# A change to a kernel

A Trainium2 kernel in Tile. Each change is traced through the code before it is run; then its result is given, and at the end why.

## The inputs

The reference program's inputs, by name, type and shape:

~~~text
x: float32 [12500, 256]
src: int32 [200000]
dst: int32 [200000]
L0_gnn_W_pre: float32 [256, 256]
L0_gnn_b_pre: float32 [256]
L0_gnn_W1: float32 [256, 256]
L0_gnn_b1: float32 [256]
L0_gnn_W2: float32 [256, 256]
L0_gnn_b2: float32 [256]
L0_gnn_W_post: float32 [256, 256]
L0_gnn_b_post: float32 [256]
L1_gnn_weight: float32 [256, 256]
L1_gnn_attn_l: float32 [4, 64]
L1_gnn_attn_r: float32 [4, 64]
~~~

## The kernel

This version passes the check below. Parts that the changes do not touch are left out, as marked.

~~~python
from contextlib import ExitStack
import concourse.bass as bass
import concourse.tile as tile
from concourse import mybir
from concourse._compat import with_exitstack
from concourse.masks import make_identity
F32 = mybir.dt.float32
BF16 = mybir.dt.bfloat16
I32 = mybir.dt.int32
AF = mybir.ActivationFunctionType
ALU = mybir.AluOpType
AX = mybir.AxisListType
PSUM = bass.MemoryType.PSUM
DRAM = bass.MemoryType.DRAM
P = 128
EPS = 1e-5
SLOPE = 0.01
NOWHERE = 1 << 20
def general_path(
    ctx: ExitStack,
# ... lines 21 to 26 left out
    w1: bass.AP,
# ... lines 28 to 36 left out
):
    nc = tc.nc
    N, D = x.shape
    (E,) = src.shape
    H, C = attn_l.shape
    KC = D // P
    WT = 2
    WN = WT * P
    NW = -(-N // WN)
    NT = NW * WT
    ET = -(-E // P)
    EG = -(-ET // P)
# ... lines 49 to 51 left out
    const = ctx.enter_context(tc.tile_pool(name="const", bufs=1))
    work = ctx.enter_context(tc.tile_pool(name="work", bufs=2))
    psum = ctx.enter_context(tc.tile_pool(name="psum", bufs=2, space=PSUM))
    dram = ctx.enter_context(tc.tile_pool(name="dram", bufs=1, space=DRAM))
# ... lines 56 to 61 left out
    nc.gpsimd.iota(iota_n, pattern=[[1, WN]], base=0, channel_multiplier=0,
                   allow_small_or_imprecise_dtypes=True)
    eps = const.tile([P, 1], F32, name="eps")
    nc.vector.memset(eps, EPS)
    src_t = const.tile([P, EG * P], I32, name="src_t")
    dst_t = const.tile([P, EG * P], F32, name="dst_t")
    dst_i = const.tile([P, NT], I32, name="dst_i")
    al_i = const.tile([P, NT], I32, name="al_i")
    dinv = const.tile([P, NT], F32, name="dinv")
    bounds = const.tile([1, 2, NW], I32, name="bounds")
    rows = const.tile([P, NT, D], F32, name="rows")
# ... lines 73 to 80 left out
    with tc.tile_pool(name="prep", bufs=1) as prep:
        full = E // (P * P)
        whole, rest = divmod(E - full * P * P, P)
        def load_edges(e, pad, name):
            t = prep.tile([P, EG, P], I32, name=name)
# ... lines 86 to 96 left out
        dst_r = load_edges(dst, NOWHERE, "dst_r")
# ... lines 98 to 101 left out
        wa = load_w(w1, "wa")
        dst_f = prep.tile([P, EG, P], F32, name="dst_f")
        nc.vector.tensor_copy(dst_f, dst_r)
        src_f = prep.tile([P, EG, P], F32, name="src_f")
        nc.scalar.activation(src_f, src_r, AF.Copy)
        for g0 in range(0, EG, 4):
            g1 = min(g0 + 4, EG)
            for f, t in ((dst_f, dst_t), (src_f, src_t)):
# ... lines 110 to 115 left out
        nc.vector.tensor_scalar(al_i, src_t[:, :NT], float(DA // H), float(D // H),
                                op0=ALU.mult, op1=ALU.add)
# ... lines 118 to 120 left out
        nc.vector.scalar_tensor_tensor(real, dst_f, float(NOWHERE), dst_f,
                                       op0=ALU.is_lt, op1=ALU.mult)
# ... lines 123 to 125 left out
        nc.gpsimd.iota(lo, pattern=[[0, EG], [WN, NW]], base=0, channel_multiplier=0,
                       allow_small_or_imprecise_dtypes=True)
        number = prep.tile([P, EG, NW], F32, name="number")
        nc.gpsimd.iota(number, pattern=[[P, EG], [0, NW]], base=0, channel_multiplier=1,
                       allow_small_or_imprecise_dtypes=True)
        may = prep.tile([P, EG, NW], F32, name="may")
        nc.vector.tensor_tensor(may, t_max[:, :, None].to_broadcast([P, EG, NW]), lo, ALU.is_ge)
        nc.vector.tensor_scalar(lo, lo, float(WN - 1), None, op0=ALU.add)
        below = prep.tile([P, EG, NW], F32, name="below")
        nc.vector.tensor_tensor(below, t_min[:, :, None].to_broadcast([P, EG, NW]), lo, ALU.is_le)
        nc.vector.tensor_mul(may, may, below)
        ends = prep.tile([P, EG, NW], F32, name="ends")
        nc.vector.scalar_tensor_tensor(ends, number, 1.0, may, op0=ALU.add, op1=ALU.mult)
        nc.vector.scalar_tensor_tensor(number, number, -float(NOWHERE), may,
                                       op0=ALU.add, op1=ALU.mult)
# ... lines 141 to 148 left out
        nc.vector.tensor_scalar(col[:, 0:1], col[:, 0:1], float(NOWHERE), None, op0=ALU.add)
# ... lines 150 to 154 left out
    with tc.tile_pool(name="deg", bufs=1) as deg:
        whole_i = deg.tile([P, EG * P], I32, name="whole_i")
        nc.vector.tensor_copy(whole_i, dst_t)
        part_i = deg.tile([P, EG * P], I32, name="part_i")
        place = deg.tile([P, EG * P], BF16, name="place")
        tile_of = deg.tile([P, EG * P], BF16, name="tile_of")
        nc.vector.tensor_scalar(part_i, whole_i, P - 1, None, op0=ALU.bitwise_and)
# ... lines 162 to 165 left out
        iota_b = deg.tile([P, P], BF16, name="iota_b")
# ... lines 167 to 169 left out
        for t0 in range(0, ET, B):
            n = min(B, ET - t0)
            hot_p = deg.tile([P, B, P], BF16, name="hot_p", bufs=2)
            hot_t = deg.tile([P, B, NT], BF16, name="hot_t", bufs=2)
            for v, hot, m in ((place, hot_p, P), (tile_of, hot_t, NT)):
                nc.vector.tensor_tensor(hot[:, :n, :],
                                        v[:, t0:t0 + n, None].to_broadcast([P, n, m]),
                                        iota_b[:, None, :m].to_broadcast([P, n, m]), ALU.is_equal)
# ... lines 178 to 180 left out
        root = deg.tile([P, NT], F32, name="root")
        nc.scalar.activation(root, count, AF.Sqrt, bias=1.0)
        nc.vector.reciprocal(dinv, root)
    def load_x(w, name):
        t = work.tile([P, WT, D], F32, name=name, bufs=3)
        n0, n1 = w * WN, min((w + 1) * WN, N)
        k, r = divmod(n1 - n0, P)
        if k < WT:
            nc.vector.memset(t[:, k:, :], 0.0)
        if k:
            nc.sync.dma_start(t[:, :k, :],
                              x[n0:n0 + k * P, :].rearrange("(c p) d -> p c d", p=P))
        if r:
            nc.sync.dma_start(t[:r, k, :], x[n0 + k * P:n1, :])
        return t
    def normed(v):
        stats = work.tile([P, WT, 6], F32, name="stats")
        mv = work.tile([P, WT, 2], F32, name="mv")
        for c in range(WT):
            nc.vector.bn_stats(stats[:, c, :], v[:, c, :])
            nc.vector.bn_aggr(mv[:, c, :], stats[:, c, :])
        dev = work.tile([P, WT], F32, name="dev")
        nc.scalar.activation(dev, mv[:, :, 1], AF.Sqrt, bias=eps)
        nc.vector.reciprocal(dev, dev)
        h = work.tile([P, WT, D], F32, name="h")
        for c in range(WT):
            nc.vector.tensor_scalar(h[:, c, :], v[:, c, :], mv[:, c, 0:1], dev[:, c:c + 1],
                                    op0=ALU.subtract, op1=ALU.mult)
# ... lines 209 to 221 left out
    def to_table(ht, w_sb, w, table):
        for c in range(WT):
# ... lines 224 to 226 left out
            nc.vector.tensor_scalar(rows[:, t, :], po, dinv[:, t:t + 1], None, op0=ALU.mult)
        nc.gpsimd.dma_start(table[w * WN:(w + 1) * WN, :].rearrange("(c p) d -> p c d", p=P),
                            rows[:, w * WT:(w + 1) * WT, :])
    def add_edges(table):
        with tc.tile_pool(name="edges", bufs=2) as ep:
            for w in range(NW):
# ... lines 233 to 237 left out
                with tc.For_i(first, end, U) as t:
                    to = ep.tile([P, U], F32, name="to")
                    nc.vector.tensor_scalar(to, dst_t[:, bass.ds(t, U)], float(-w * WN), None,
                                            op0=ALU.add)
                    frm = ep.tile([P, U], I32, name="frm")
                    nc.vector.tensor_copy(frm, src_t[:, bass.ds(t, U)])
                    acc = [psum.tile([P, D], F32, name=f"acc{c}", bufs=1) for c in range(WT)]
                    for j in range(U):
# ... lines 246 to 249 left out
                        hot = ep.tile([P, WN], F32, name="hot", bufs=4)
                        nc.vector.tensor_scalar(hot, iota_n, to[:, j:j + 1], None,
                                                op0=ALU.is_equal)
                        for c in range(WT):
                            nc.tensor.matmul(acc[c], hot[:, c * P:(c + 1) * P], got,
                                             start=(j == 0), stop=(j == U - 1))
                    for c in range(WT):
                        r = rows[:, w * WT + c, :]
                        nc.vector.tensor_add(r, r, acc[c])
    def received(w, bias):
        h = work.tile([P, WT, D], F32, name="h")
        for c in range(WT):
            t = w * WT + c
            nc.vector.scalar_tensor_tensor(h[:, c, :], rows[:, t, :], dinv[:, t:t + 1], bias,
                                           op0=ALU.mult, op1=ALU.add)
        return h
    for w in range(NW):
        ht = relu_turned(normed(load_x(w, "xt")))
# ... lines 268 to 273 left out
        for m in range(KC):
            nc.scalar.activation(h1[:, m, :], pm[:, m, :], AF.Identity, bias=bp[:, m:m + 1])
# ... lines 276 to 283 left out
    for i, a in enumerate((attn_l, attn_r)):
        ar = load_row(a.rearrange("h c -> (h c)"), f"attn{i}")
        for k in range(KC):
            prod = work.tile([P, H, C], F32, name="prod")
            nc.vector.tensor_mul(prod.rearrange("p h c -> p (h c)"), wg[:, k, :D], ar)
            nc.vector.tensor_reduce(wg[:, k, D + i * H:D + (i + 1) * H], prod, AX.X, ALU.add)
# ... lines 290 to 293 left out
    for w in range(NW):
        xb = load_x(w, "xt")
        for c in range(WT):
            nc.gpsimd.tensor_tensor(xb[:, c, :], xb[:, c, :], bor, ALU.add)
        ht = relu_turned(received(w, b2r))
        for c in range(WT):
            po = psum.tile([P, D], F32, name="po")
            times(ht, wo, c, po)
            nc.vector.tensor_add(rows[:, w * WT + c, :], po, xb[:, c, :])
        ht = relu_turned(normed(rows[:, w * WT:(w + 1) * WT, :]))
        got = work.tile([P, WT, DA], F32, name="xa")
        for c in range(WT):
            pm = psum.tile([P, DA], F32, name="pm")
            times(ht, wg, c, pm)
            nc.scalar.activation(got[:, c, :], pm, AF.Copy)
        nc.sync.dma_start(table3[w * WN:(w + 1) * WN, :].rearrange("(c p) d -> p c d", p=P), got)
    G = 7
    left = table3[:].rearrange("n (a h) -> (n a) h", h=H)
    with tc.tile_pool(name="att", bufs=2) as ap:
        for t0 in range(0, NT, G):
# ... lines 314 to 325 left out
            nc.vector.scalar_tensor_tensor(s[:, :g, :], s[:, :g, :], SLOPE, s[:, :g, :],
                                           op0=ALU.mult, op1=ALU.max)
            m = ap.tile([P, G], F32, name="m")
            nc.vector.tensor_reduce(m[:, :g], s[:, :g, :], AX.X, ALU.max)
            nc.vector.tensor_sub(s[:, :g, :], s[:, :g, :],
                                 m[:, :g, None].to_broadcast([P, g, H]))
            nc.scalar.activation(s[:, :g, :], s[:, :g, :], AF.Exp)
            nc.vector.tensor_reduce(m[:, :g], s[:, :g, :], AX.X, ALU.add)
            nc.vector.reciprocal(m[:, :g], m[:, :g])
            nc.vector.tensor_mul(s[:, :g, :], s[:, :g, :],
                                 m[:, :g, None].to_broadcast([P, g, H]))
            res = ap.tile([P, G, D], F32, name="res", bufs=3)
            for j in range(g):
                part = ap.tile([P, H, C], F32, name="part")
                nc.vector.tensor_mul(part, xa[:, j, :D].rearrange("p (h c) -> p h c", h=H),
                                     s[:, j, :, None].to_broadcast([P, H, C]))
                mix = ap.tile([P, C], F32, name="mix")
                nc.vector.tensor_reduce(mix, part.rearrange("p h c -> p c h"), AX.X, ALU.add)
                nc.vector.tensor_add(res[:, j, :].rearrange("p (h c) -> p h c", h=H),
                                     rows[:, t0 + j, :].rearrange("p (h c) -> p h c", h=H),
                                     mix[:, None, :].to_broadcast([P, H, C]))
# ... lines 347 to 353 left out
def fast_path(
    ctx: ExitStack,
# ... lines 356 to 362 left out
    w1: bass.AP,
# ... lines 364 to 372 left out
):
    nc = tc.nc
    N, D = x.shape
    (E,) = src.shape
    H, C = attn_l.shape
    KC = D // P
    J = 14
    CE = J * P
    NCH = -(-E // CE)
    NT = -(-N // P)
    assert D == H * C
    M = 112
    LAG = 96
    OFF = 2 * LAG + P
    BW = OFF + P
    D1 = D + 4
    DA = D + 2 * H
    DR = D + H
    G = 7
    NG = NT // G
    assert NG * G == NT
    nj = [min(J, -(-(E - c * CE) // P)) for c in range(NCH)]
    complete = [min(max((M * c - LAG) // P, 0), NT) for c in range(NCH)] + [NT]
    assert NCH <= P and complete[NCH - 1] >= NT - 2
    const = ctx.enter_context(tc.tile_pool(name="fconst", bufs=1))
    dram = ctx.enter_context(tc.tile_pool(name="fdram", bufs=1, space=DRAM))
    table1 = dram.tile([NT * P, D1], F32, name="ftable1")
    table2 = dram.tile([NT * P, D], F32, name="ftable2")
    kept_x = dram.tile([NT * P, D], F32, name="kept_x")
    AC = -(-N // CE)
    XW = (M * (AC - 1) + OFF + P - 1) // P + 1
    assert AC * J == NT and AC * CE <= E and XW < NT
# ... lines 405 to 409 left out
    nc.gpsimd.iota(iota_w, pattern=[[1, P]], base=0, channel_multiplier=0,
                   allow_small_or_imprecise_dtypes=True)
    eps = const.tile([P, 1], F32, name="feps")
    nc.vector.memset(eps, EPS)
    warm = const.tile([P, 1], F32, name="warm")
    nc.scalar.activation(warm, eps, AF.Sqrt)
    src_t = const.tile([P, NCH, J], I32, name="fsrc_t")
    to_t = const.tile([P, NCH, J], F32, name="to_t")
    offs = const.tile([1, NCH], I32, name="offs")
    dinv = const.tile([P, NT], F32, name="fdinv")
    dinv2 = const.tile([P, NT], F32, name="fdinv2")
    root_t = const.tile([NT, P], F32, name="root_t")
    base_b = const.tile([P, NCH], F32, name="base_b")
    row_i = const.tile([P, AC], I32, name="row_i")
    keeps = const.tile([NCH, 2], F32, name="keeps")
    counted = const.tile([1, 1], F32, name="fcounted")
    lane = const.tile([P, 1], F32, name="lane")
    nc.gpsimd.iota(lane, pattern=[[0, 1]], base=0, channel_multiplier=1,
                   allow_small_or_imprecise_dtypes=True)
    wf = const.tile([P, KC, D], F32, name="wf")
    bb = const.tile([2, D], F32, name="bb")
    with tc.tile_pool(name="fprep", bufs=1) as prep:
        LB = 16
        R = 2 * LB
        NL = 2 * LAG + P
        L = 7
        c_of = [0, 28, 56, 84, 105, NCH]
        NPT = len(c_of) - 1
        CP = [c_of[k + 1] - c_of[k] for k in range(NPT)]
        Q = [n // L for n in CP]
        I = J * max(Q)
        BLOCK = 4 * max(CP)
        JB = [min(BLOCK // n, J) for n in CP]
        NA = NT * P // LB
        AW = [(n * M + NL) // LB + 2 for n in CP]
        AW = [n + n % 2 for n in AW]
        assert all(n % L == 0 for n in CP) and M % LB == 0 and max(AW) <= 256
# ... lines 447 to 454 stand in the diff
            for c0, c1 in ((0, some), (some, NCH - 1)):
                nc.sync.dma_start(t[c0:c1, :],
                                  e[c0 * CE:c1 * CE].rearrange("(c e) -> c e", e=CE))
            nc.sync.dma_start(t[NCH - 1:NCH, :last], e[None, (NCH - 1) * CE:])
            return t
        dst_r = load_edges(dst, NOWHERE, "fdst_r")
        wp = prep.tile([P, KC, D], F32, name="fwp")
        nc.scalar.dma_start(wp, w_pre.rearrange("(k p) n -> p k n", p=P))
        wa = prep.tile([P, KC, D], F32, name="fwa")
        nc.scalar.dma_start(wa, w1.rearrange("(k p) n -> p k n", p=P))
        bp = prep.tile([P, KC], F32, name="fbp")
# ... lines 466 to 474 stand in the diff
                nc.gpsimd.memset(xt[:, k:, :], 0.0)
            nc.sync.dma_start(xt[:, :k, :D],
                              x[n0:n0 + k * P, :].rearrange("(c p) d -> p c d", p=P))
            if r:
                nc.sync.dma_start(xt[:r, k, :D], x[n0 + k * P:n1, :])
# ... lines 480 to 486 stand in the diff
        nc.gpsimd.memset(zeros, 0.0)
        slide = prep.tile([P, 2 * I - 1], BF16, name="slide")
        nc.gpsimd.memset(slide, 0.0)
        nc.gpsimd.memset(slide[:, I - 1:I], 1.0)
        iota_r = prep.tile([P, R, BLOCK], BF16, name="iota_r")
        nc.gpsimd.iota(iota_r, pattern=[[1, R], [0, BLOCK]], base=0, channel_multiplier=0,
                       allow_small_or_imprecise_dtypes=True)
        perm = prep.tile([NCH, NPT, max(Q), L], F32, name="perm")
        nc.gpsimd.memset(perm, 0.0)
        for k in range(NPT):
            p = perm[:, k, :Q[k], :]
            nc.gpsimd.affine_select(out=p, in_=p, compare_op=ALU.not_equal, fill=1.0,
                                    base=-c_of[k], pattern=[[-L, Q[k]], [-1, L]],
                                    channel_multiplier=1)
        iota_a = prep.tile([I, L, max(AW)], BF16, name="iota_a")
        nc.gpsimd.iota(iota_a, pattern=[[0, L], [1, max(AW)]], base=0, channel_multiplier=0,
                       allow_small_or_imprecise_dtypes=True)
        sel = prep.tile([2 * R, P // LB, P], F32, name="sel")
        nc.gpsimd.memset(sel, 0.0)
        for r0, base, keep in ((0, 0, [-1, LB - 1]), (R, LB, [1, -LB])):
            s = sel[r0:r0 + R]
            nc.gpsimd.affine_select(out=s, in_=s, compare_op=ALU.not_equal, fill=1.0, base=base,
                                    pattern=[[-LB, P // LB], [1, P]], channel_multiplier=-1)
            nc.gpsimd.affine_select(out=s, in_=s, compare_op=ALU.is_ge, fill=0.0, base=keep[1],
                                    pattern=[[0, P // LB], [0, P]], channel_multiplier=keep[0])
        low_i = prep.tile([NCH, J], I32, name="low_i")
        nc.vector.tensor_scalar(low_i, dst_r.rearrange("c (j e) -> c j e", e=P)[:, :, 0],
# ... lines 514 to 520 stand in the diff
        by_kq = prep.tile([NCH, NPT, max(Q)], F32, name="by_kq")
        nc.vector.tensor_reduce(by_kq, perm, AX.X, ALU.add)
        by_kl = prep.tile([NCH, NPT, L], F32, name="by_kl")
        nc.vector.tensor_reduce(by_kl, perm.rearrange("c k q l -> c k l q"), AX.X, ALU.add)
        low_q = [prep.tile([NCH, J, q], F32, name=f"low_q{k}") for k, q in enumerate(Q)]
        for k, q in enumerate(Q):
            nc.gpsimd.tensor_mul(low_q[k], low[:, :, None].to_broadcast([NCH, J, q]),
# ... lines 528 to 562 stand in the diff
                pt = psum.tile([P, D], F32, name="fw")
                for i in range(KC):
                    nc.tensor.transpose(pt[:, i * P:(i + 1) * P], wp[:, i, k * P:(k + 1) * P],
                                        ident)
                nc.scalar.activation(wpt[:, k, :], pt, AF.Copy)
            for i in range(KC):
                pw = psum.tile([P, D], F32, name="fw")
                for k in range(KC):
                    nc.tensor.matmul(pw, wpt[:, k, i * P:(i + 1) * P], wa[:, k, :],
                                     start=(k == 0), stop=(k == KC - 1))
                nc.scalar.activation(wf[:, i, :], pw, AF.Copy)
            pw = psum.tile([P, D], F32, name="fw")
            for k in range(KC):
                nc.tensor.matmul(pw[:1, :], bp[:, k:k + 1], wa[:, k, :], start=(k == 0),
                                 stop=(k == KC - 1))
            nc.scalar.activation(bb[:1, :], pw[:1, :], AF.Copy)
        with tc.tile_pool(name="fpsum", bufs=2, space=PSUM) as psum, \
                tc.tile_pool(name="cpsum", bufs=1, space=PSUM) as cpsum:
            AB = -(-NA // 512)
            count = [cpsum.tile([R, 512], F32, name=f"count{i}") for i in range(AB)]
            for i in range(AB):
                nc.tensor.matmul(count[i], zeros[:, :R], zeros, start=True, stop=False,
                                 skip_group_check=True)
            def turned(rows, t, copy):
                for j0 in range(0, J, 4):
                    n = min(4, J - j0)
                    pt = psum.tile([P, 4, NCH], F32, name="ft")
                    for j in range(j0, j0 + n):
                        nc.tensor.transpose(pt[:, j - j0, :], rows[:, j * P:(j + 1) * P],
                                            ident[:NCH, :NCH])
                    copy(t[:, j0:j0 + n, :], pt[:, :n, :])
            def by_act(o, i):
                nc.scalar.activation(o, i, AF.Copy)
            turned(near, near_t, by_act)
            a_bf = prep.tile([I, NPT, L], BF16, name="a_bf")
            pa = psum.tile([I, NPT, L], F32, name="ft")
            for k, q in enumerate(Q):
                nc.tensor.matmul(pa[:J * q, k, :], low_q[k].rearrange("c j q -> c (j q)"),
# ... lines 601 to 609 stand in the diff
            def count_block(k, j0):
                m = min(JB[k], J - j0)
                n, q_n, rows = CP[k], Q[k], J * Q[k]
                hot = prep.tile([P, R * BLOCK], BF16, name="hot_r", bufs=2)
                hot = hot[:, :R * m * n].rearrange("p (r j c) -> p r j c", j=m, c=n)
                near = near_t[:, None, j0:j0 + m, c_of[k]:c_of[k + 1]]
                nc.vector.tensor_tensor(
                    hot, near.to_broadcast([P, R, m, n]),
                    iota_r[:, :, :m * n].rearrange("p r (j c) -> p r j c", c=n), ALU.is_equal)
                if j0 == 0:
                    parts[k] = cpsum.tile([I, R, L], F32, name="tiles", bufs=2)[:rows]
                for j in range(m):
                    for q in range(q_n):
                        i = (j0 + j) * q_n + q
                        nc.tensor.matmul(parts[k], slide[:, I - 1 - i:I - 1 - i + rows],
                                         hot[:, :, j, q * L:(q + 1) * L], start=(i == 0),
                                         stop=(i == rows - 1))
            def place(k):
# ... lines 628 to 637 stand in the diff
                    for l in range(L):
                        nc.tensor.matmul(count[i][:, b0 - i * 512:b1 - i * 512], tiles[:, :, l],
                                         hot[:, l, b0 - a0:b1 - a0], start=False, stop=False,
                                         skip_group_check=True)
                w0, w1 = w_of[k], w_of[k + 1]
                nw = w1 - w0
                BQ = P // LB
                cs = prep.tile([2 * R, nw * BQ], F32, name=f"counted{k}")
                if w0 == 0:
                    nc.gpsimd.memset(cs[R:, 0:1], 0.0)
                for r0, a0 in ((0, w0 * BQ), (R, w0 * BQ - 1)):
                    a, end = max(a0, 0), a0 + nw * BQ
                    while a < end:
                        i, o = divmod(a, 512)
                        m = min(end - a, 512 - o)
                        by_act(cs[r0:r0 + R, a - a0:a - a0 + m], count[i][:, o:o + m])
                        a += m
                parts[k] = psum.tile([P, NT], F32, name="fdegs", bufs=1)
                cq = cs.rearrange("r (w q) -> r q w", q=BQ)
# ... lines 657 to 674 stand in the diff
                nc.vector.tensor_mul(sc[:, w0:w1], sc[:, w0:w1], dinv[:, w0:w1])
                nc.vector.scalar_tensor_tensor(nb[:, w0:w1], mv[:, w0:w1, 0], -1.0, sc[:, w0:w1],
                                               op0=ALU.mult, op1=ALU.mult)
                to_scale.extend(range(w0 // G, w1 // G))
            to_scale = []
            def scale(both):
                g = to_scale.pop(0)
                t = xs[g]
                nc.gpsimd.tensor_copy(t[:, :, D], dinv[:, g * G:(g + 1) * G])
                for i in range(G):
                    w = g * G + i
                    h = t[:, i, :D]
                    if both and i % 2:
                        nc.vector.tensor_scalar(h, h, sc[:, w:w + 1], nb[:, w:w + 1],
                                                op0=ALU.mult, op1=ALU.add)
                        nc.vector.tensor_scalar(h, h, 0.0, None, op0=ALU.max)
                    else:
                        nc.scalar.activation(h, h, AF.Relu, bias=nb[:, w:w + 1],
# ... lines 693 to 718 stand in the diff
        nc.tensor.transpose(pk[:, 0, :NCH], off, ident[:NCH, :NCH])
        nc.vector.tensor_copy(offs, pk[:, 0, :NCH])
        some = prep.tile([P, 1], F32, name="degs")
        nc.vector.tensor_reduce(some, deg, AX.X, ALU.add)
        nc.tensor.transpose(pk[:, 1, :], some, ident)
        nc.vector.tensor_reduce(counted, pk[:, 1, :], AX.X, ALU.add)
        nc.vector.tensor_scalar(counted, counted, float(E + NT * P), None, op0=ALU.is_equal)
        wide = prep.tile([NCH, P], F32, name="wide")
        nc.vector.tensor_copy(wide, base.to_broadcast([NCH, P]))
        pb = psum.tile([P, NCH], F32, name="fb")
        nc.tensor.matmul(pb, wide, ident[:NCH, :NCH], start=True, stop=True)
        nc.vector.tensor_copy(base_b, pb)
        nc.vector.tensor_scalar(row_i, base_b[:, :AC], lane, float(XW * P - 1), op0=ALU.add,
                                op1=ALU.min)
        pr = psum.tile([NT, P], F32, name="fr")
        nc.tensor.transpose(pr, root, ident)
        nc.vector.tensor_copy(root_t, pr)
        wpsum.close()
    wb = const.tile([P, KC, D], F32, name="fwb")
    wo = const.tile([P, KC, D], F32, name="fwo")
    b2r = const.tile([1, D], F32, name="fb2r")
    bor = const.tile([1, D], F32, name="fbor")
    wg = const.tile([P, KC, DA], F32, name="fwg")
    def check_chunks(work, psum):
        last = E - (NCH - 1) * CE
        far = work.tile([P, 2, NCH], F32, name="far2", bufs=1)
        nc.vector.tensor_reduce(far[:, 0, :], to_t, AX.X, ALU.min)
        c, (n, r) = NCH - 1, divmod(last, P)
        nc.vector.tensor_reduce(far[:, 1, :c], to_t[:, :c, :], AX.X, ALU.max)
        nc.vector.tensor_reduce(far[:, 1, c:], to_t[:, c, None, :n], AX.X, ALU.max)
        if r:
            nc.vector.tensor_tensor(far[:r, 1, c:], far[:r, 1, c:], to_t[:r, c, n:n + 1], ALU.max)
        pt = psum.tile([P, KC + 1, P], F32, name="fpt", bufs=1)
        for i in range(2):
# ... lines 753 to 756 left out
        nc.vector.tensor_scalar(ends[:, 0:1], ends[:, 0:1], 0.0, None, op0=ALU.is_ge)
        nc.vector.tensor_tensor(ends[:, 1:2], ends[:, 1:2], keeps[:, 1:2], ALU.is_lt)
        nc.vector.tensor_mul(ends[:, 0:1], ends[:, 0:1], ends[:, 1:2])
        nc.vector.tensor_mul(ends[:, 0:1], ends[:, 0:1], keeps[:, 0:1])
        nc.tensor.transpose(pt[:1, 2, :NCH], ends[:, 0:1], ident[:NCH, :NCH])
        kept = work.tile([1, 1], F32, name="n_kept", bufs=1)
        nc.vector.tensor_reduce(kept, pt[:1, 2, :NCH], AX.X, ALU.add)
        nc.vector.tensor_add(kept, kept, counted)
        nc.vector.tensor_scalar(bad_row, kept, -1.0, float(NCH + 1), op0=ALU.mult, op1=ALU.add)
    def load_late(work):
# ... lines 767 to 770 left out
        for i, a in enumerate((attn_r, attn_l)):
            ar = work.tile([P, D], F32, name="far", bufs=1)
            nc.scalar.dma_start(ar, a.rearrange("h c -> (h c)").partition_broadcast(P))
            for k in range(KC):
                prod = work.tile([P, H, C], F32, name="fprod", bufs=1)
                nc.vector.tensor_mul(prod.rearrange("p h c -> p (h c)"), wg[:, k, :D], ar)
                nc.vector.tensor_reduce(wg[:, k, D + i * H:D + (i + 1) * H], prod, AX.X,
                                        ALU.add)
    def convolve(ep, table, stride, width, ahead, with_sum, psum, prepare, finish):
        state = {"w": 0, "n": 0}
        due, taken = [], {}
        new_rows = [max(min(P, NT * P - P * w - BW), 0) for w in range(NT)]
        def at(t, step, fills=None, then=None):
            d = {"t": t, "n": state["n"], "step": step, "fills": fills, "then": then}
            state["n"] += 1
            due.append(d)
            return d
        def do(d):
            if d in due:
                due.remove(d)
# ... lines 791 to 795 left out
        def run(now=None):
            while due:
                d = min(due, key=lambda d: (d["t"], d["n"]))
# ... lines 799 to 803 left out
            sbuf = work.tile([1, BW], F32, name="sbuf", bufs=4) if with_sum else None
# ... lines 805 to 811 left out
        def turn_sums(rows, i, v):
            for k in range(KC):
                nc.tensor.transpose(v["pt"][:, i * KC + k, :], rows[:, k * P:(k + 1) * P], ident)
            if with_sum:
                nc.tensor.transpose(v["ps"][:, i, :], rows[:, D:D + 1], ident)
# ... lines 817 to 835 left out
        def hot_of(c):
            n = nj[c]
            h = ep.tile([P, J, P], F32, name="fhot", bufs=3)
            nc.vector.tensor_tensor(h[:, :n, :], iota_p[:, None, :].to_broadcast([P, n, P]),
                                    to_t[:, c, :n, None].to_broadcast([P, n, P]), ALU.is_equal)
            return h
        def close(c, acc, t):
            sb = work.tile([P, width], F32, name="fsums", bufs=3)
            nc.scalar.activation(sb, acc, AF.Copy)
            v = {}
            near = c + 3 >= NCH
# ... lines 847 to 851 left out
            def add(now):
                buf, sbuf = state["buf"]
                off = nc.values_load(offs[0:1, c:c + 1], engines=(mybir.EngineType.DVE,),
                                     min_val=0, max_val=OFF,
                                     skip_runtime_bounds_check_because="clamped on the chip")
                b = buf[:, :, bass.ds(off, P)]
                nc.vector.tensor_add(b, b, v["pt"][:, :KC, :])
                if with_sum:
                    b = sbuf[:, bass.ds(off, P)]
                    nc.vector.tensor_add(b, b, v["ps"][:, 0, :])
                shift(now)
            def shift(now):
# ... lines 864 to 867 left out
                pre, rows = state["next"]
                steps = finish(w, buf, sbuf, pre)
                if w + 1 < NT:
                    nxt, nxs = new_buf()
                    nc.vector.tensor_copy(nxt[:, :, :BW - P], buf[:, :, P:])
                    if rows is None:
# ... lines 874 to 876 left out
                    if with_sum:
                        nc.vector.tensor_copy(nxs[:, :BW - P], sbuf[:, P:])
                        if rows is None:
# ... lines 880 to 884 left out
                for i, (o, step, fills) in reversed(list(enumerate(steps))):
                    then = at(now + (i + 1 if near else o), lambda _, step=step: step(), fills, then)
# ... lines 887 to 890 left out
            at(t + (1 if c + 1 == NCH else 4 if near else 8), turn)
            at(t + (2 if c + 1 == NCH else 6 if near else 13), add)
        tiles = [(c, j) for c in range(NCH) for j in range(nj[c])]
        hots = {0: hot_of(0)}
        for t, (c, j) in enumerate(tiles):
            if j == 0:
                acc = psum.tile([P, width], F32, name="facc", bufs=2 if not with_sum else 3)
            if j == 0:
                gots = ep.tile([P, J, stride], F32, name="fgot", bufs=ahead)
# ... lines 900 to 907 left out
            if j == nj[c] - 1:
                close(c, acc, t)
            run(t)
        run()
    def in_psum(psum, w, name, shape, other, other_shape, bufs=1):
# ... lines 913 to 921 left out
    def finish1(work, psum, w, buf, sbuf, fs):
# ... lines 923 to 929 left out
        def e():
            o = work.tile([P, D], F32, name="fo", bufs=3)
            nc.scalar.activation(o, v["po"], AF.Relu, scale=dinv2[:, w:w + 1])
# ... lines 933 to 937 left out
    with tc.tile_pool(name="psum1", bufs=1, space=PSUM) as psum, \
            tc.tile_pool(name="edges1", bufs=1) as ep, \
            tc.tile_pool(name="fwork1", bufs=2) as work:
        convolve(ep, table1, D1, D + 1, 4, True, psum, lambda w: prepare1(work, w),
# ... lines 942 to 951 left out
    def finish2(work, psum, w, buf, pre):
# ... lines 953 to 970 left out
        def g():
            x2 = v["x2"] = work.tile([P, D], F32, name="fx2", bufs=3)
            nc.vector.scalar_tensor_tensor(x2, v["po"], dinv[:, w:w + 1], v["x"],
                                           op0=ALU.mult, op1=ALU.add)
            nc.sync.dma_start(kept_x[w * P:(w + 1) * P, :], x2)
            st = work.tile([P, 6], F32, name="st2")
            nc.vector.bn_stats(st, x2)
            mv = v["mv"] = work.tile([P, 2], F32, name="mv2")
            nc.vector.bn_aggr(mv, st)
            v["sc"] = work.tile([P, 1], F32, name="sc2")
            nc.scalar.activation(v["sc"], mv[:, 1:2], AF.Sqrt, bias=eps)
        def h():
            nc.vector.reciprocal(v["sc"], v["sc"])
            v["nb"] = work.tile([P, 1], F32, name="nb2")
            nc.vector.scalar_tensor_tensor(v["nb"], v["mv"][:, 0:1], -1.0, v["sc"],
                                           op0=ALU.mult, op1=ALU.mult)
            v["h"] = work.tile([P, D], F32, name="h2")
            nc.scalar.activation(v["h"], v["x2"], AF.Relu, bias=v["nb"], scale=v["sc"])
# ... lines 989 to 992 left out
        def k():
            v["ht"] = work.tile([P, KC, P], F32, name="ht2")
            nc.scalar.activation(v["ht"], v["pt2"][:, :KC, :], AF.Copy)
# ... lines 996 to 1002 left out
        def r():
            xa = work.tile([P, DA], F32, name="fxa")
            nc.scalar.activation(xa[:, d0:], v["px"], AF.Copy)
# ... lines 1006 to 1012 left out
    def load_ends(pool, c, bufs):
        to_all = pool.tile([P, CE], I32, name="to_all", bufs=bufs)
        nc.sync.dma_start(to_all, dst[c * CE:(c + 1) * CE].partition_broadcast(P))
        return to_all
    def turn_hots(pool, c, to_all, bufs):
        hot_t[c] = pool.tile([P, CE], F32, name="hot_t", bufs=bufs)
        nc.vector.tensor_scalar(hot_t[c], to_all, base_b[:, c:c + 1], lane,
                                op0=ALU.subtract, op1=ALU.is_equal)
    ap = ctx.enter_context(tc.tile_pool(name="fatt", bufs=2))
    rows = [ap.tile([P, DR], F32, name="rows", bufs=AC) for c in range(AC)]
    EARLY = 3
    with tc.tile_pool(name="psum2", bufs=1, space=PSUM) as psum, \
            tc.tile_pool(name="edges2", bufs=1) as ep, \
            tc.tile_pool(name="fwork2", bufs=2) as work:
# ... lines 1027 to 1030 left out
        for c in range(AC):
            nc.gpsimd.indirect_dma_start(
                out=rows[c], out_offset=None, in_=table_r[:],
                in_offset=bass.IndirectOffsetOnAxis(ap=row_i[:, c:c + 1], axis=0))
    with tc.tile_pool(name="fmixes", bufs=2) as mp, \
            tc.tile_pool(name="apsum", bufs=1, space=PSUM) as psum:
# ... lines 1037 to 1042 left out
        def ends_of(g):
            xa = ends[g] = mp.tile([P, G, DR], F32, name="fxg", bufs=4)
            for i in range(G):
                c, j = divmod(g * G + i, J)
# ... lines 1047 to 1049 left out
                nc.tensor.matmul(px, hot_t[c][:, j * P:(j + 1) * P], rows[c], start=True,
                                 stop=True)
                nc.scalar.activation(xa[:, i, :], px, AF.Copy)
        def mix(g):
            xa, xr, t0 = ends.pop(g), kept.pop(g), g * G
            al = mp.tile([P, G, H], F32, name="fal", bufs=4)
            for i in range(G):
                c, j = divmod(t0 + i, J)
# ... lines 1058 to 1062 left out
            nc.vector.scalar_tensor_tensor(s, s, SLOPE, s, op0=ALU.mult, op1=ALU.max)
            m = mp.tile([P, G], F32, name="fm")
            nc.vector.tensor_reduce(m, s, AX.X, ALU.max)
            nc.vector.tensor_sub(s, s, m[:, :, None].to_broadcast([P, G, H]))
            nc.scalar.activation(s, s, AF.Exp)
            nc.vector.tensor_reduce(m, s, AX.X, ALU.add)
            nc.vector.reciprocal(m, m)
            share = psum.tile([P, G, H], F32, name="share", bufs=1)
            nc.vector.tensor_mul(share, s, m[:, :, None].to_broadcast([P, G, H]))
            xh = xa[:, :, :D].rearrange("p g (h c) -> p g h c", h=H)
            h2 = H // 2
            near = mp.tile([P, h2, G, C], F32, name="near")
            far = psum.tile([P, h2, 512], F32, name="far", bufs=1)
            far = far[:, :, :G * C].rearrange("p h (g c) -> p h g c", c=C)
            for v, o in ((near, 0), (far, h2)):
                nc.vector.tensor_mul(v.rearrange("p h g c -> p g h c"), xh[:, :, o:o + h2, :],
                                     share[:, :, o:o + h2, None].to_broadcast([P, G, h2, C]))
            some = mp.tile([P, G, C], F32, name="some")
            nc.vector.tensor_add(some, near[:, 0], far[:, 0])
            more = psum.tile([P, G, C], F32, name="more", bufs=1)
            nc.vector.tensor_add(more, near[:, 1], far[:, 1])
            mixed = psum.tile([P, G, C], F32, name="fmix", bufs=1)
            nc.vector.tensor_add(mixed, some, more)
            res = mp.tile([P, G, D], F32, name="fres", bufs=2)
            nc.vector.tensor_add(res.rearrange("p g (h c) -> p g h c", h=H),
                                 xr.rearrange("p g (h c) -> p g h c", h=H),
                                 mixed[:, :, None, :].to_broadcast([P, G, H, C]))
# ... lines 1090 to 1097 left out
        for g in range(NG + 2):
            if g < NG:
# ... lines 1100 to 1103 left out
def kernel_body(tc, *args):
    nc = tc.nc
    with tc.tile_pool(name="flag", bufs=1) as flag:
        bad = flag.tile([1, 1], I32, name="bad")
        with ExitStack() as ctx:
# ... lines 1109 to 1112 left out
        with tc.If(n_bad > 0):
            with ExitStack() as ctx:
# ... lines 1115 to 1119 left out
def kernel(**inputs):
# ... lines 1121 to 1125 left out
    for name in _INS:
        a = _np.ascontiguousarray(inputs[name])
        arrays[f"in_{name}_dram"] = a
        args.append(nc.dram_tensor(f"in_{name}_dram", a.shape, mybir.dt.from_np(a.dtype), kind="ExternalInput").ap())
    for i, (shape, dtype) in enumerate(_OUTS):
        dt = mybir.dt.from_np(_np.dtype(dtype))
        args.append(nc.dram_tensor(f"out_{i}_dram", shape, dt, kind="ExternalOutput").ap())
# ... lines 1133 to 1136 left out
~~~

## The check

Each version is built for the chip and then run in the instruction-level simulator with its race detector on. The run must end, and the outputs must be finite and agree with the reference within bounds. A version can fail by a data race, a semaphore race, a deadlock, NaN or inf, wrong values, a read of memory that it has not written, or a refusal by the build. The simulator fills memory that was never written with NaN and refuses most reads of bytes that still belong to an earlier tile. Tile gives a tile its slot at its first write; tiles of one tag take their slots in the order in which the code first writes them, while other ready work may be reordered; a deadlock over slots is found when the kernel is built.

## Change 1, to the kernel above

~~~diff
--- before.py
+++ after.py
@@ -447,8 +447,10 @@
         a_of = [max(M * c - LAG, 0) // LB for c in c_of[:-1]]
         w_of = [0] + [((M * c - LAG) // P) // G * G for c in c_of[1:-1]] + [NT]
         last = E - (NCH - 1) * CE
+        edges = ExitStack()
+        rows_p = edges.enter_context(tc.tile_pool(name="frows", bufs=1))
         def load_edges(e, pad, name):
-            t = prep.tile([NCH, CE], I32, name=name)
+            t = rows_p.tile([NCH, CE], I32, name=name)
             if last < CE:
                 nc.vector.memset(t[:, last:], pad)
             some = (NCH - 1) // 16 * 16
@@ -466,9 +468,9 @@
         nc.scalar.dma_start(bp, b_pre.rearrange("(k p) -> p k", p=P))
         nc.scalar.dma_start(bb[1:2, :], b1[None, :])
         xs = []
-        def load_x(g):
+        def load_x(g, pool):
             n0, n1 = g * G * P, min((g + 1) * G * P, N)
-            xt = prep.tile([P, G, D1], F32, name="fxt", bufs=XB)
+            xt = pool.tile([P, G, D1], F32, name="fxt", bufs=XB if g < XB else NG - XB)
             nc.gpsimd.memset(xt[:, :, D:], 0.0)
             k, r = divmod(n1 - n0, P)
             if k < G:
@@ -480,7 +482,7 @@
             xs.append(xt)
         XB = 11
         for g in range(XB):
-            load_x(g)
+            load_x(g, prep)
             if g == 1:
                 src_r = load_edges(src, 0, "fsrc_r")
         zeros = prep.tile([1, 512], BF16, name="zeros")
@@ -514,7 +516,7 @@
                                 ~(LB - 1), None, op0=ALU.bitwise_and)
         low = prep.tile([NCH, J], F32, name="low")
         nc.vector.tensor_copy(low, low_i)
-        near = prep.tile([NCH, CE], F32, name="near_f")
+        near = rows_p.tile([NCH, CE], F32, name="near_f")
         nc.vector.tensor_tensor(near.rearrange("c (j e) -> c j e", e=P),
                                 dst_r.rearrange("c (j e) -> c j e", e=P),
                                 low[:, :, None].to_broadcast([NCH, J, P]), ALU.subtract)
@@ -528,35 +530,21 @@
                                  by_kq[:, k, None, :q].to_broadcast([NCH, J, q]))
         base = prep.tile([NCH, 1], F32, name="base")
         nc.vector.tensor_copy(base, dst_r[:, 0:1])
-        to_f = prep.tile([NCH, CE], F32, name="fto_f")
-        nc.vector.tensor_scalar(to_f, dst_r, base, None, op0=ALU.subtract)
         near_t = prep.tile([P, J, NCH], BF16, name="near_t")
         deg = prep.tile([P, NT], F32, name="fdeg")
         root = prep.tile([P, NT], F32, name="froot")
         mv = prep.tile([P, NT, 2], F32, name="fmv")
         sc = prep.tile([P, NT], F32, name="fsc")
         nb = prep.tile([P, NT], F32, name="fnb")
-        mean = prep.tile([NCH, 1], F32, name="fmean")
-        nc.gpsimd.iota(mean, pattern=[[0, 1]], base=-LAG, channel_multiplier=M,
-                       allow_small_or_imprecise_dtypes=True)
-        nc.gpsimd.tensor_scalar(mean, mean, 0.0, None, op0=ALU.max)
-        mean_i = prep.tile([NCH, 1], I32, name="mean_i")
-        nc.gpsimd.tensor_copy(mean_i, mean)
-        nc.vector.tensor_scalar(mean_i, mean_i, ~(P - 1), None, op0=ALU.bitwise_and)
-        off = prep.tile([NCH, 1], F32, name="off")
-        nc.gpsimd.tensor_copy(off, mean_i)
-        nc.gpsimd.tensor_scalar(off, off, float(P * NT), None, op0=ALU.min)
-        nc.gpsimd.tensor_sub(off, base, off)
-        ok = prep.tile([NCH, 2], F32, name="ok")
-        nc.gpsimd.tensor_sub(keeps[:, 1:2], mean, base)
-        nc.gpsimd.tensor_scalar(keeps[:, 0:1], keeps[:, 1:2], 0.0, None, op0=ALU.is_le)
-        nc.gpsimd.tensor_scalar(keeps[:, 1:2], keeps[:, 1:2], float(NL), float(P), op0=ALU.add,
-                                op1=ALU.min)
-        nc.gpsimd.tensor_scalar(ok[:, 0:1], off, 0.0, None, op0=ALU.is_ge)
-        nc.gpsimd.tensor_scalar(ok[:, 1:2], off, float(OFF), None, op0=ALU.is_le)
-        for i in range(2):
-            nc.gpsimd.tensor_mul(keeps[:, 0:1], keeps[:, 0:1], ok[:, i:i + 1])
-        nc.gpsimd.tensor_scalar(off, off, 0.0, float(OFF), op0=ALU.max, op1=ALU.min)
+        def stats(g):
+            w0 = g * G
+            st = prep.tile([P, G, 6], F32, name="fstats", bufs=2)
+            for i in range(G):
+                nc.vector.bn_stats(st[:, i, :], xs[g][:, i, :D])
+            for i in range(G):
+                nc.vector.bn_aggr(mv[:, w0 + i, :], st[:, i, :])
+            nc.scalar.activation(sc[:, w0:w0 + G], mv[:, w0:w0 + G, 1], AF.Sqrt, bias=eps)
+        stats(0)
         with tc.tile_pool(name="wpsum", bufs=2, space=PSUM) as psum:
             wpt = prep.tile([P, KC, D], F32, name="wpt")
             for k in range(KC):
@@ -601,9 +589,20 @@
                                  by_kl[:, k, :], start=True, stop=True)
                 nc.scalar.activation(a_bf[:J * q, k, :], pa[:J * q, k, :], AF.Copy,
                                      scale=1.0 / LB, bias=-float(a_of[k]))
-            turned(to_f, to_t.rearrange("p c j -> p j c"), by_act)
-            src_f = prep.tile([NCH, CE], F32, name="fsrc_f")
+            hot_n = []
+            for k, q in enumerate(Q):
+                h = prep.tile([I, L * max(AW)], BF16, name="hot_n", bufs=NPT)
+                h = h[:J * q, :L * AW[k]].rearrange("i (l a) -> i l a", a=AW[k])
+                nc.gpsimd.tensor_sub(h, iota_a[:J * q, :, :AW[k]],
+                                     a_bf[:J * q, k, :, None].to_broadcast([J * q, L, AW[k]]))
+                nc.gpsimd.tensor_scalar(h, h, 0.0, None, op0=ALU.is_equal)
+                hot_n.append(h)
+            def turn_to():
+                to_f = rows_p.tile([NCH, CE], F32, name="fto_f")
+                nc.vector.tensor_scalar(to_f, dst_r, base, None, op0=ALU.subtract)
+                turned(to_f, to_t.rearrange("p c j -> p j c"), by_act)
             def turn_src():
+                src_f = rows_p.tile([NCH, CE], F32, name="near_f")
                 nc.scalar.activation(src_f, src_r, AF.Copy)
                 turned(src_f, src_t.rearrange("p c j -> p j c"), by_act)
             parts = {}
@@ -628,10 +627,7 @@
                 rows, aw = J * Q[k], AW[k]
                 tiles = prep.tile([I, R, L], BF16, name="tiles_b", bufs=2)[:rows]
                 nc.scalar.activation(tiles, parts[k], AF.Copy)
-                hot = prep.tile([I, L * max(AW)], BF16, name="hot_n", bufs=2)
-                hot = hot[:rows, :L * aw].rearrange("i (l a) -> i l a", a=aw)
-                nc.vector.tensor_tensor(hot, a_bf[:rows, k, :, None].to_broadcast([rows, L, aw]),
-                                        iota_a[:rows, :, :aw], ALU.is_equal)
+                hot = hot_n[k]
                 a0, a1 = a_of[k], min(a_of[k] + aw, NA)
                 for i in range(a0 // 512, -(-a1 // 512)):
                     b0, b1 = max(a0, i * 512), min(a1, (i + 1) * 512)
@@ -657,18 +653,9 @@
                 for q in range(BQ):
                     nc.tensor.matmul(parts[k][:, :nw], sel[:, q, :], cq[:, q, :],
                                      start=(q == 0), stop=(q == BQ - 1))
-            def stats(g):
-                w0 = g * G
-                st = prep.tile([P, G, 6], F32, name="fstats", bufs=2)
-                for i in range(G):
-                    nc.vector.bn_stats(st[:, i, :], xs[g][:, i, :D])
-                for i in range(G):
-                    nc.vector.bn_aggr(mv[:, w0 + i, :], st[:, i, :])
-                nc.scalar.activation(sc[:, w0:w0 + G], mv[:, w0:w0 + G, 1], AF.Sqrt, bias=eps)
             def norms(k):
                 w0, w1 = w_of[k], w_of[k + 1]
-                nc.vector.tensor_scalar(deg[:, w0:w1], parts[k][:, :w1 - w0], 1.0, None,
-                                        op0=ALU.add)
+                nc.scalar.activation(deg[:, w0:w1], parts[k][:, :w1 - w0], AF.Copy, bias=1.0)
                 nc.scalar.activation(root[:, w0:w1], deg[:, w0:w1], AF.Sqrt)
                 nc.vector.reciprocal(sc[:, w0:w1], sc[:, w0:w1])
                 nc.vector.reciprocal(dinv[:, w0:w1], root[:, w0:w1])
@@ -693,26 +680,61 @@
                                              scale=sc[:, w:w + 1])
                 nc.sync.dma_start(
                     table1[g * G * P:(g + 1) * G * P, :].rearrange("(c p) d -> p c d", p=P), t)
-                if g + XB < NG:
-                    load_x(g + XB)
-            stats(0)
             blocks = [(k, j0) for k in range(NPT) for j0 in range(0, J, JB[k])]
+            n_stats, due = 1, []
             for s, (k, j0) in enumerate(blocks):
                 count_block(k, j0)
-                if s + 1 < NG:
-                    stats(s + 1)
+                if s % 2 == 0:
+                    stats(n_stats)
+                    n_stats += 1
                 if j0 + JB[k] >= J:
                     place(k)
-                if k and (j0 == JB[k] or JB[k] >= J):
-                    norms(k - 1)
+                    due.append((s + 2, k))
+                if due and due[0][0] == s:
+                    norms(due.pop(0)[1])
+                if s == 0:
+                    turn_to()
                 if s == 1:
                     turn_src()
-                if to_scale:
-                    scale(k == NPT - 1)
-            norms(NPT - 1)
+                    edges.close()
+                    more = edges.enter_context(tc.tile_pool(name="fmore", bufs=1))
+                    for g in range(XB, NG):
+                        load_x(g, more)
+                if to_scale and to_scale[0] < n_stats:
+                    scale(False)
+            while n_stats < NG or due:
+                if n_stats < NG:
+                    stats(n_stats)
+                    n_stats += 1
+                if due:
+                    norms(due.pop(0)[1])
+                if to_scale and to_scale[0] < n_stats:
+                    scale(False)
             while to_scale:
                 scale(True)
             nc.vector.reciprocal(dinv2, deg)
+        edges.close()
+        mean = prep.tile([NCH, 1], F32, name="fmean")
+        nc.gpsimd.iota(mean, pattern=[[0, 1]], base=-LAG, channel_multiplier=M,
+                       allow_small_or_imprecise_dtypes=True)
+        nc.gpsimd.tensor_scalar(mean, mean, 0.0, None, op0=ALU.max)
+        mean_i = prep.tile([NCH, 1], I32, name="mean_i")
+        nc.gpsimd.tensor_copy(mean_i, mean)
+        nc.vector.tensor_scalar(mean_i, mean_i, ~(P - 1), None, op0=ALU.bitwise_and)
+        off = prep.tile([NCH, 1], F32, name="off")
+        nc.gpsimd.tensor_copy(off, mean_i)
+        nc.gpsimd.tensor_scalar(off, off, float(P * NT), None, op0=ALU.min)
+        nc.gpsimd.tensor_sub(off, base, off)
+        ok = prep.tile([NCH, 2], F32, name="ok")
+        nc.gpsimd.tensor_sub(keeps[:, 1:2], mean, base)
+        nc.gpsimd.tensor_scalar(keeps[:, 0:1], keeps[:, 1:2], 0.0, None, op0=ALU.is_le)
+        nc.gpsimd.tensor_scalar(keeps[:, 1:2], keeps[:, 1:2], float(NL), float(P), op0=ALU.add,
+                                op1=ALU.min)
+        nc.gpsimd.tensor_scalar(ok[:, 0:1], off, 0.0, None, op0=ALU.is_ge)
+        nc.gpsimd.tensor_scalar(ok[:, 1:2], off, float(OFF), None, op0=ALU.is_le)
+        for i in range(2):
+            nc.gpsimd.tensor_mul(keeps[:, 0:1], keeps[:, 0:1], ok[:, i:i + 1])
+        nc.gpsimd.tensor_scalar(off, off, 0.0, float(OFF), op0=ALU.max, op1=ALU.min)
         wpsum = ctx.enter_context(ExitStack())
         psum = wpsum.enter_context(tc.tile_pool(name="kpsum", bufs=1, space=PSUM))
         pk = psum.tile([1, 2, P], F32, name="ft")
~~~

### Trace

1. The hunks, in order.
- `edges`/`rows_p` ("frows"): `fdst_r` and `fsrc_r` move there from `prep`.
- `load_x(g, pool)`: tag `fxt`, 11 slots in `prep`, `NG - XB` slots in a later pool.
- `near` moves to `rows_p`, tag `near_f`.
- `to_f` and the `mean`/`off`/`keeps` block leave their place; `stats` and `stats(0)` move up.
- `hot_n`: five tiles built on GpSimd by subtract and compare; `turn_to`; `src_f` takes tag `near_f`.
- `place` uses `hot_n[k]`.
- `norms`: `deg` now written by ScalarE.
- Block loop: `stats` on even `s`, `norms` through `due` two blocks late, `edges.close()` and pool "fmore" at `s == 1`, drain loop at the end.
- The `mean`/`off`/`keeps` block returns after `edges.close()`.

2. Numbers from the asserts. `assert AC * J == NT` makes NT a multiple of 14. `w_of` contains ((112*105 - 96)//128)//7*7 = 91, so NT exceeds 91. `complete[NCH - 1] >= NT - 2` with NCH <= 128 and (NCH - 105) a multiple of 7 leaves NCH at 112, 119 or 126, giving 96, 102 or 108 complete windows. NT = 112 would need 110, so NT = 98 and NG = 14. The last part has 7, 14 or 21 chunks, so max(CP) = 28 and BLOCK = 112. JB = 4, 4, 4, 5 for the first four parts. Blocks: s = 0-3 (k=0), 4-7 (k=1), 8-11 (k=2), 12-14 (k=3), then k=4 from s = 15. `w_of` = [0, 21, 42, 70, 91, 98].

3. Pool "frows". Is a row tile read after the close at s = 1? `dst_r` feeds `low_i`, `near`, `base` and `turn_to` (s = 0). `src_r` feeds `turn_src` (s = 1, before `edges.close()`). The later `off` block reads `base`, held in `prep`. No printed line reads a row tile after the close. "fmore" tiles may land on those bytes, which Tile orders by its own dependencies. Closed.

4. Tag `near_f`, one slot. `near` is read last in `turned(near, near_t, by_act)`, before the loop. Inside `count_block`, `near` is a local view of `near_t`. For its slot, the first write of `src_f` waits only for the transposes of `near`; no cycle. Closed.

5. Name binding. `turn_to` reads `base` when called. The loop `for r0, base, keep` ran before `base = prep.tile(...)`, so the tile is what it sees. `off` is written before `nc.tensor.transpose(pk[:, 0, :NCH], off, ...)`. Closed.

6. Space. `hot_n` goes from 2 to 5 slots of 7*218*2 = 3052 bytes, +9156; one 7168-byte row tile goes (five to four). Net growth is 1988 bytes. "fmore" holds three `fxt` tiles, of the same size that used to rotate. With D = 256 `fxt` is 7280 bytes, so "fmore" has 21840 against 28672 in "frows". A rough sum of the printed tiles on that size stays near 200,000 bytes, below the about 208 KiB the Trainium skill calls usable under "SBUF — State Buffer". No refusal seen.

7. `hot_n` operands. GpSimd reads `iota_a` and `a_bf`, both SBUF bf16, and writes SBUF; no PSUM operand. A nonzero difference of bf16 integers stays nonzero, and `is_equal` with 0.0 gives the old one-hot. Closed. The new `deg` activation reads PSUM on ScalarE, which can read it, with an immediate bias as `a_bf` uses. Closed.

8. `load_x` for g = 11, 12, 13 at s = 1: `xs` grows in order, and `bufs` = 3 serves three tiles. Are all `xs[g]` there before `stats(g)`? `stats(11)` comes only in the drain loop. Closed.

9. `fdegs`, bufs=1. place(0) at s = 3 and norms(0) at 5; place(1) at 7 and norms(1) at 9; place(2) at 11 and norms(2) at 13. place(3) at s = 14 has due 16. With NCH = 112, place(4) comes at s = 15 and creates the next `fdegs` before norms(3) is written in code. Is that a cycle? The `sel` matmuls of place(4) wait for the slot. Its release needs norms(3)'s activation on `parts[3]`, which reads and writes nothing place(4) produces. That activation can be scheduled while the matmuls wait, as it is on ScalarE and they are on TensorE. No closed cycle follows from the printed lines, though it is tight.

10. `norms` against `stats`. norms(k) runs `nc.vector.reciprocal(sc[:, w0:w1], sc[:, w0:w1])` and reads `mv[:, w0:w1, 0]`. The only writers of raw `sc` and `mv` are the `stats(g)` calls, seven columns each. Were all groups of the part written by then?
- Start: `stats(0)`, `n_stats = 1`.
- s = 0 writes 1, s = 2 writes 2, s = 4 writes 3. norms(0) at s = 5 needs columns 0:21, groups 0-2. Covered.
- s = 6 writes 4, s = 8 writes 5. norms(1) at s = 9 needs 21:42, groups 3-5. Covered exactly.
- s = 10 writes 6, s = 12 writes 7. norms(2) at s = 13 needs 42:70, groups 6-9. `n_stats` is 8, so groups 8 and 9, columns 56:70, have no writer yet.

11. Does a guard hold norms(2) back? The condition is `if due and due[0][0] == s:` with nothing about `n_stats`. The guard `to_scale[0] < n_stats` stands only before `scale`. In the old code `stats(s + 1)` ran on every block, so by the old norms(2) at s = 13 all groups were written. Here the reciprocal reads `sc[:, 56:70]`, allocated by `stats(0)` but never written there. No dependency can defer the read to a later writer: `stats(8)` at s = 14 follows in code, so its write of `sc` is ordered after the read.

12. Consequence. Those columns hold the NaN fill. If the read were let through, `reciprocal`, `tensor_mul` and the `nb` instruction would carry it on, and `nb` also reads unwritten `mv[:, 56:70, 0]`. `stats(8)` then overwrites `sc` with the raw root, but `nb[:, 56:70]` is never recomputed, so `scale(8)` would take a NaN bias. norms(3) in the drain loop has the same fault: it needs groups 10-12. One `stats` is called per drain pass, so at its turn only `stats(9)` has been added, and columns 70:91 are unwritten.

13. Remaining places. The moved `mean`/`keeps` block has its inputs, and `keeps` is read later by `check_chunks`. The in-place GpSimd steps keep each partition on its own core. No fault.

14. Weighing. The read of `sc[:, 56:70]` in norms(2) is certain on every schedule, since the writing `stats` calls come later in the code. The `fdegs` ordering of step 9 is only a possible build deadlock. Any NaN results would be a consequence of the same read. The forecast is failure, met first as a read of never-written columns of `sc` at the reciprocal of part 2, with NaN as the other face of the same fault.

Verdict before the run: it reads memory that it has not written, or goes out of bounds (chance of passing: 4 in 100).

### Result

The version read memory that it had not written, or went out of bounds.

~~~text
RuntimeError: Attempt to read data for sbuf tensor fsc_214 (id: 61) accessed memory that's partially uninitialized
~~~

## Trying a fix

Steps 10 to 12 found it: `fsc_214` is the `fsc` tile `sc`, read at columns 56:70 by the reciprocal of norms(2). The drain's norms(3) has the same slip. `norms` itself must first issue every missing `stats`, which serves both callers and keeps the new pace.

~~~diff
--- before.py
+++ after.py
@@ -655,5 +655,9 @@
                                      start=(q == 0), stop=(q == BQ - 1))
             def norms(k):
+                nonlocal n_stats
                 w0, w1 = w_of[k], w_of[k + 1]
+                while n_stats * G < w1:
+                    stats(n_stats)
+                    n_stats += 1
                 nc.scalar.activation(deg[:, w0:w1], parts[k][:, :w1 - w0], AF.Copy, bias=1.0)
                 nc.scalar.activation(root[:, w0:w1], deg[:, w0:w1], AF.Sqrt)
~~~

norms(2) now issues stats(8) and stats(9) first; norms(3) has thirteen groups and norms(4) fourteen, each issued once, so `sc` and `mv` are written before both are read. No tile is added, and groups 11 to 13 are loaded at `s == 1`. The failing version had already been built, so its slot order held. What remains is a fault hidden in the moved pools, the GpSimd `hot_n` or the added early `stats` calls; none shows in the printed lines. Chance of passing: 87 in 100.

The patched version passed the check.

The pass confirms the catch-up: norms(2) now issues stats(8) and stats(9), and later parts get theirs, so it cures the fault (not run on a chip). "Keeps the new pace" is true only outside these calls, where `stats` bunch. "The drain's norms(3)" assumes NCH = 112; for 119 or 126 it falls at s = 16, in the loop. Calling `stats` on each block, as before the change, would also serve, but undoes that line.

## Why change 1 failed

The rule is from the code: outside a run-time loop, a write that stands later in the code cannot feed an earlier read, and no dependency defers the read to it. Before the change, `stats(s + 1)` on every block up to s = 12 had written all 14 groups before norms(2) at s = 13. A chip would be harmed too (not run): `stats(8)` overwrites `sc` with the raw root, with no later reciprocal or `dinv` product, and `nb[:, 56:70]` keeps values built from stale bytes.

The trace in hindsight. Step 10 decided it and holds, counting `n_stats` as 8 at norms(2) against a need for groups 6-9; step 11, which also holds, confirmed that only `scale` is guarded. The recount of `w_of`, the block numbers and NT = 98 agrees.

Step 6 took D = 256; the run reached the simulator, so the build found the space. The `fdegs` doubt of step 9 is settled by the builds; for NCH = 112 the kernel before the change also had place(4) ahead of norms(3). Step 12 places norms(3) in the drain loop, which holds only for NCH = 112, but norms(3) finds only groups up to 9 for 119 and 126 too. The patched version covers that second shortfall of step 12 with the same loop in `norms`.

To carry over. When a change slows the producer of per-group columns and schedules their consumer by a separate counter, tabulate both counters at each consumer call, including the widest part, and check that the producer's count covers the columns read at every reader, not only at the last stage, whether by a guard or by the fixed order of the code.
